# A change to a kernel

A Trainium2 kernel in Tile. Each change is traced through the code before it is run; then its result is given, and at the end why.

## The inputs

From the reference program:

~~~python
kernel_name = 'mk_metaformer_d2_conv_nhwc256_88efe6'
~~~

The reference program's inputs, by name, type and shape:

~~~text
x: float32 [2, 64, 64, 256]
L0_conv_qkv_w: float32 [256, 768]
L0_conv_qkv_b: float32 [768]
L0_conv_dw_w: float32 [3, 3, 1, 768]
L0_conv_dw_b: float32 [768]
L0_conv_off_pconv_w: float32 [8, 64, 64, 3, 3]
L0_conv_off_w: float32 [8, 18, 256]
L0_conv_off_b: float32 [8, 18]
L0_conv_mask_pconv_w: float32 [64, 64, 3, 3]
L0_conv_mask_w: float32 [9, 256]
L0_conv_mask_b: float32 [9]
L0_conv_proj_w: float32 [256, 256]
L0_conv_proj_b: float32 [256]
L0_ffn_W_gat: float32 [256, 16]
L0_ffn_att_src: float32 [4, 4]
L0_ffn_att_dst: float32 [4, 4]
L0_ffn_b_gat: float32 [16]
L0_ffn_ln_gamma: float32 [16]
L0_ffn_ln_beta: float32 [16]
L0_ffn_W1: float32 [4, 256, 512]
L0_ffn_b1: float32 [4, 512]
L0_ffn_W2: float32 [4, 512, 256]
L0_ffn_b2: float32 [4, 256]
L0_ffn_edge_index: int32 [2, 1048576]
L1_conv_Wq: float32 [256, 256]
L1_conv_bq: float32 [256]
L1_conv_Wk: float32 [256, 256]
L1_conv_bk: float32 [256]
L1_conv_Wv: float32 [256, 256]
L1_conv_bv: float32 [256]
L1_conv_Wo: float32 [256, 256]
L1_conv_bo: float32 [256]
L1_conv_logit_scale: float32 [8, 1, 1]
L1_conv_cpb_w1: float32 [2, 512]
L1_conv_cpb_b1: float32 [512]
L1_conv_cpb_w2: float32 [512, 8]
L1_ffn_gate_w: float32 [256, 8]
L1_ffn_gate_b: float32 [8]
L1_ffn_W1: float32 [8, 256, 512]
L1_ffn_b1: float32 [8, 512]
L1_ffn_W2: float32 [8, 512, 256]
L1_ffn_b2: float32 [8, 256]
~~~

## The kernel

This version passes the check below. Parts that the changes do not touch are left out, as marked.

~~~python
import math
from contextlib import ExitStack
import numpy as np
import concourse.bass as bass
import concourse.tile as tile
from concourse import bass_isa, mybir
from concourse._compat import with_exitstack
from concourse.bass import ds
from concourse.masks import make_identity
F32 = mybir.dt.float32
I32 = mybir.dt.int32
AF = mybir.ActivationFunctionType
ALU = mybir.AluOpType
AX = mybir.AxisListType
PSUM = bass.MemoryType.PSUM
DRAM = bass.MemoryType.DRAM
P = 128
B, H, W, C = 2, 64, 64, 256
# ... lines 19 to 21 left out
TPI = HW // P
CC = C // P
G, K, HC = 8, 9, 32
# ... lines 25 to 29 left out
E1 = 8
FF = 512
NF = FF // P
WH = 8
# ... lines 34 to 96 left out
    heads = (p[:, None] // HC == np.arange(4)[None]).astype(np.float32)
# ... lines 98 to 100 left out
    tri = (p[:, None] < p[None]).astype(np.float32)
    cst = np.concatenate([grid, heads, blocks, vmask, gbase, wm, tri], 1)
# ... lines 103 to 109 left out
class Net:
    def __init__(self, ctx, tc, I, out):
        self.tc, self.nc, self.I, self.out = tc, tc.nc, I, out
        self.const = ctx.enter_context(tc.tile_pool(name="const", bufs=1))
        nc = self.nc
        self.ident = self.const.tile([P, P], F32, name="ident")
# ... lines 116 to 122 left out
    def col(self, name, i=0):
        at = COL[name][0] + i
        return self.colt[:, at : at + 1]
    def row(self, name):
        at, w = ROW[name]
        return self.rowt[:, at : at + w]
    def cst(self, name):
        at, w = CST[name]
        return self.cstt[:, at : at + w]
    def layernorm(self, pool, xs, outs, eps):
        nc, n = self.nc, len(xs)
        mv = pool.tile([P, n, 2], F32, name="ln_mv")
        for i, x in enumerate(xs):
            st = pool.tile([P, 6], F32, name="ln_st")
            nc.vector.bn_stats(st, x)
            nc.vector.bn_aggr(mv[:, i, :], st)
        sd = pool.tile([P, n], F32, name="ln_sd")
        nc.vector.tensor_scalar(sd, mv[:, :, 1], eps, None, ALU.add)
        nc.scalar.activation(sd, sd, AF.Sqrt)
        nc.vector.reciprocal(sd, sd)
        for i, (x, o) in enumerate(zip(xs, outs)):
            nc.vector.tensor_scalar(o, x, mv[:, i, 0:1], sd[:, i : i + 1], ALU.subtract, ALU.mult)
# ... lines 145 to 154 left out
        tc, nc, I = self.tc, self.nc, self.I
# ... lines 156 to 159 left out
            pr = dp.tile([3 * C, B, H + 2, PW], F32, name="pr")
# ... lines 161 to 178 left out
                        ps = pp.tile([P, 4, P], F32, name="ps_t")
# ... lines 180 to 265 left out
                        ps = pp.tile([P, 4, P], F32, name="ps_t")
# ... lines 267 to 307 left out
                nc.vector.tensor_copy(sel[:, s, 4 * s : 4 * s + 4], self.cst("heads"))
# ... lines 309 to 410 left out
                red = one.tile([P, W], F32, name="red")
# ... lines 412 to 420 left out
                wy = two.tile([P, 3, 9 * W], F32, name="wy", tag="lk")
# ... lines 422 to 425 left out
                wt = one.tile([P, 3, 3, 9 * W], F32, name="wt")
# ... lines 427 to 447 left out
                wt = two.tile([P, 3, 3, K, W], F32, name="wt")
# ... lines 449 to 493 left out
    def project_out(self, od):
        tc, nc, I = self.tc, self.nc, self.I
        xv = I["x"].rearrange("(t p) c -> p t c", p=P)
        ov = od.rearrange("(t h b) x c -> b h x t c", h=2, b=B)
        with tc.tile_pool(name="po1", bufs=1) as one, tc.tile_pool(name="po2", bufs=3) as two, \
# ... lines 499 to 501 left out
            for t4 in range(0, NT, 4):
# ... lines 503 to 508 left out
                for i in range(4):
                    pso = pp.tile([P, CC, P], F32, name="ps_o")
                    for k in range(CC):
                        nc.tensor.transpose(pso[:, k, :], o[:, i, k * P : (k + 1) * P], self.ident)
                    oT = two.tile([P, CC, P], F32, name="oT")
# ... lines 514 to 518 left out
    def qkv_maps(self, b, sp, table):
        tc, nc, I = self.tc, self.nc, self.I
# ... lines 521 to 523 left out
        with tc.tile_pool(name="qkv1", bufs=1) as one, tc.tile_pool(name="qkv2", bufs=2) as two, \
                tc.tile_pool(name="qkvps", bufs=2, space=PSUM) as pp:
# ... lines 526 to 529 left out
            for t4 in range(0, TPI, 4):
                xt = two.tile([P, 4, C], F32, name="xt")
                nc.sync.dma_start(xt, xv[:, b * TPI + t4 : b * TPI + t4 + 4, :])
                xs = [xt[:, i, :] for i in range(4)]
                self.layernorm(two, xs, xs, 1e-6)
                for k in range(CC):
                    ps = pp.tile([P, 4, P], F32, name="ps_t")
# ... lines 537 to 539 left out
            def project(c):
                pad = two.tile([P, H + 2, PW], F32, name="pad")
                nc.gpsimd.memset(pad[:, 0, :], 0.0)
                nc.gpsimd.memset(pad[:, H + 1, :], 0.0)
                nc.gpsimd.memset(pad[:, 1 : H + 1, 0:1], 0.0)
                nc.gpsimd.memset(pad[:, 1 : H + 1, PW - 1 : PW], 0.0)
                for y in range(0, H, 8):
                    ps = pp.tile([P, 8, W], F32, name="ps_q")
                    for k in range(CC):
                        nc.tensor.matmul(
                            ps.rearrange("p a b -> p (a b)"),
                            lhsT=wq[:, k, c * P : (c + 1) * P],
                            rhs=xT[:, k, y * W : (y + 8) * W],
                            start=(k == 0),
                            stop=(k == CC - 1),
                        )
                    nc.scalar.activation(
                        pad[:, 1 + y : 9 + y, 1 : W + 1], ps, AF.Identity, bias=self.col("qkv_b", c)
                    )
                return pad
# ... lines 560 to 591 left out
    def offset_weights(self, pool):
        tc, nc, I = self.tc, self.nc, self.I
        wt = pool.tile([P, 9, NOM], F32, name="w_off")
# ... lines 595 to 598 left out
        with tc.tile_pool(name="offw", bufs=2) as wp, tc.tile_pool(name="offps", bufs=2, space=PSUM) as pp:
            wlo = wp.tile([64, NOM], F32, name="wlo", bufs=1)
            nc.sync.dma_start(wlo, I["off_wT"][0:64, :])
            for g in range(G + 1):
                n, at = (2 * K, g * 2 * K) if g < G else (K, NOFF)
                pc = wp.tile([64, 64, 9], F32, name="pc")
                nc.sync.dma_start(pc.rearrange("p a b -> p (a b)"), I["pconv"][g])
                ps = pp.tile([64, 9, n], F32, name="ps")
# ... lines 607 to 612 left out
    def sample_attention(self, b, sp, table, q0, q1, woff, woff1, gridb, od):
# ... lines 614 to 617 left out
        with tc.tile_pool(name="sa1", bufs=1) as one, tc.tile_pool(name="sa2", bufs=2) as two, \
                tc.tile_pool(name="sa3", bufs=3) as three, tc.tile_pool(name="saps", bufs=2, space=PSUM) as pp:
            for t4 in range(0, TPI, TC):
# ... lines 621 to 675 left out
                for i in range(TC):
# ... lines 677 to 685 left out
                    for g in range(G):
                        gt = three.tile([P, K, 4 * 2 * HC], F32, name="gt")
                        for k in range(K):
                            at = g * K + k
                            nc.gpsimd.indirect_dma_start(
                                out=gt[:, k, :], out_offset=None, in_=table,
                                in_offset=bass.IndirectOffsetOnAxis(ap=idx[:, i, at : at + 1], axis=0),
# ... lines 693 to 709 left out
                    red = two.tile([P, G], F32, name="red")
# ... lines 711 to 724 left out
    def gathered(self, od):
        tc, nc, I = self.tc, self.nc, self.I
        with tc.tile_pool(name="l0", bufs=1) as l0, tc.tile_pool(name="tables", bufs=1, space=DRAM) as dp:
# ... lines 728 to 730 left out
            for b in range(B):
                table = dp.tile([G * HW, 4 * 2 * HC], F32, name=f"table{b}")
                with tc.tile_pool(name=f"img{b}", bufs=1) as sp:
                    q0, q1 = self.qkv_maps(b, sp, table)
                    self.sample_attention(b, sp, table, q0, q1, woff, woff1, gridb, od)
    def attention0(self, far, od, sort):
        tc, nc = self.tc, self.nc
        with tc.tile_pool(name="l0d", bufs=1, space=DRAM) as dp:
# ... lines 739 to 749 left out
    def sort_edges(self, one):
        tc, nc, I = self.tc, self.nc, self.I
        es = I["edges"][0].rearrange("(p j) -> p j", p=P)
# ... lines 753 to 758 left out
        with tc.tile_pool(name="se1", bufs=1, side="right") as op, tc.tile_pool(name="se2", bufs=2, side="right") as wp, \
                tc.tile_pool(name="seps", bufs=1, space=PSUM) as pp:
            iota = op.tile([P, P], F32, name="iota")
# ... lines 762 to 768 left out
            for c0 in range(0, NCOL, CHUNK):
# ... lines 770 to 778 left out
                for k in range(CHUNK // SUBC):
                    part = wf[:, k * SUBC : (k + 1) * SUBC]
                    at = c0 // SUBC + k
# ... lines 782 to 827 left out
            top = op.tile([P, 1], F32, name="top")
# ... lines 829 to 832 left out
    def few_edges(self, acc, few, tsrc, tdst):
# ... lines 834 to 837 left out
        with tc.tile_pool(name="ed1", bufs=1) as ep, tc.tile_pool(name="ed", bufs=2) as wp, \
                tc.tile_pool(name="oh", bufs=4) as op, tc.tile_pool(name="edps", bufs=1, space=PSUM) as pp:
# ... lines 840 to 845 left out
            def edges(words, n, psf, start, stop):
# ... lines 847 to 864 left out
                for j in range(n):
                    nc.gpsimd.indirect_dma_start(
                        out=sg[:, j, :], out_offset=None, in_=tsrc,
                        in_offset=bass.IndirectOffsetOnAxis(ap=si[:, j : j + 1], axis=0),
                    )
                    nc.gpsimd.indirect_dma_start(
                        out=dg[:, j, :], out_offset=None, in_=tdst,
                        in_offset=bass.IndirectOffsetOnAxis(ap=di[:, j : j + 1], axis=0),
# ... lines 873 to 900 left out
            ps = pp.tile([P, 3, 512], F32, name="ps")
# ... lines 902 to 909 left out
                ps = pp.tile([P, 3, 512], F32, name="psl")
# ... lines 911 to 925 left out
    def router(self, gates):
        tc, nc, I = self.tc, self.nc, self.I
        with tc.tile_pool(name="rt", bufs=1) as one, tc.tile_pool(name="rtd", bufs=1, space=DRAM) as dp:
# ... lines 929 to 935 left out
            with tc.tile_pool(name="rh", bufs=2) as hp, tc.tile_pool(name="rhps", bufs=2, space=PSUM) as pp:
                wg = hp.tile([P, CC, HE], F32, name="wg", bufs=1)
                nc.sync.dma_start(wg, I["W_gat"].rearrange("(k p) n -> p k n", p=P))
                for t4 in range(0, NT, 4):
                    tn = hp.tile([P, 4, C], F32, name="tn")
                    self.layernorm(hp, [self.xr[:, t4 + i, :] for i in range(4)], [tn[:, i, :] for i in range(4)], 1e-5)
                    for k in range(CC):
                        ps = pp.tile([P, 4, P], F32, name="ps_t")
# ... lines 944 to 958 left out
                top = hp.tile([P, HEADS], F32, name="top", bufs=1)
# ... lines 960 to 972 left out
            with tc.tile_pool(name="late", bufs=1) as lp:
# ... lines 974 to 992 left out
            with tc.tile_pool(name="fin", bufs=1) as fp:
# ... lines 994 to 1003 left out
                bc = [P, NT, HEADS, E0]
# ... lines 1005 to 1017 left out
                sq = fp.tile([P, NT, HE], F32, name="sq")
# ... lines 1019 to 1038 left out
    def experts(self, n, w1, w2, b1, b2, gates):
        tc, nc = self.tc, self.nc
        TB = 4
        with tc.tile_pool(name="xw", bufs=2) as wp, tc.tile_pool(name="xh", bufs=2) as hp, \
                tc.tile_pool(name="xb", bufs=1) as bp, tc.tile_pool(name="xps", bufs=3, space=PSUM) as pp, \
                tc.tile_pool(name="xps1", bufs=1, space=PSUM) as pb:
# ... lines 1045 to 1079 left out
    def position_table(self, table):
        tc, nc, I = self.tc, self.nc, self.I
        n = (2 * WH - 1) ** 2
        with tc.tile_pool(name="pt", bufs=1) as cp, tc.tile_pool(name="ptps", bufs=2, space=PSUM) as pp:
# ... lines 1084 to 1091 left out
                ps = pp.tile([P, n], F32, name="ps")
# ... lines 1093 to 1101 left out
    def attention1_constants(self, one, table):
        tc, nc, I = self.tc, self.nc, self.I
# ... lines 1104 to 1107 left out
        k["gate"] = one.tile([P, CC, E1], F32, name="wgate")
        nc.sync.dma_start(k["gate"], I["gate_w"].rearrange("(k p) n -> p k n", p=P))
        k["scale"] = scale = one.tile([P, CC], F32, name="scale")
        at, w = COL["ls"]
# ... lines 1112 to 1118 left out
        k["fast"], k["slow"] = one.tile([1, 1], I32, name="fast"), one.tile([1, 1], I32, name="slow")
        nc.vector.tensor_scalar(k["fast"], most, 40.0, None, ALU.is_le)
        nc.vector.tensor_scalar(k["slow"], most, 40.0, None, ALU.is_gt)
        k["bias"] = bias = one.tile([P, 4, WH, 64], F32, name="bias")
        side = 2 * WH - 1
        for m in range(64):
            base = (WH - 1 - m // WH) * side + WH - 1 - m % WH
            src = bass.AP(table.tensor, table.offset + base, [[side * side, WH], [side, WH], [1, WH]])
            nc.sync.dma_start(bias[m : m + 1, 3].rearrange("p h (y x) -> p h y x", x=WH), src.unsqueeze(0))
        nc.sync.dma_start(bias[64:P, 3], bias[0:64, 3])
        wm = self.cst("wm").rearrange("p (k m) -> p k m", k=4)
        bc = [P, WH, 64]
        nc.vector.tensor_tensor(bias[:, 3], bias[:, 3], sh.unsqueeze(2).to_broadcast(bc), ALU.subtract)
        for kind in range(4):
            nc.vector.tensor_tensor(bias[:, kind], bias[:, 3], wm[:, kind : kind + 1, :].to_broadcast(bc), ALU.add)
        k["heads"] = one.tile([P, 32], F32, name="nsel")
        nc.vector.memset(k["heads"], 0.0)
        nc.vector.tensor_copy(k["heads"][:, 0:4], self.cst("heads"))
        wide = one.tile([P, P], F32, name="wide")
        nc.vector.memset(wide, 0.0)
        for i in range(2 * CC):
            to = wide[:, 32 * i : 32 * i + 4]
            if i < CC:
                nc.vector.tensor_scalar(to, self.cst("heads"), scale[:, i : i + 1], None, ALU.mult)
            else:
                nc.vector.tensor_copy(to, self.cst("heads"))
        k["spread"] = one.tile([P, P], F32, name="spread")
        k["bo"] = one.tile([P, C], F32, name="bo2")
        with tc.tile_pool(name="a1ps", bufs=1, space=PSUM) as pp:
            ps = pp.tile([P, P], F32, name="ps")
            nc.tensor.transpose(ps, wide, self.ident)
            nc.vector.tensor_copy(k["spread"], ps)
            pb = pp.tile([P, C], F32, name="pb")
            for c in range(CC):
                nc.tensor.matmul(
                    pb, lhsT=self.col("bv", c).to_broadcast([P, P]), rhs=k["Wo"][:, c, :],
                    start=(c == 0), stop=(c == CC - 1),
                )
            nc.vector.tensor_tensor(k["bo"], pb, self.row("bo"), ALU.add)
        k["v"] = [one.tile([P, WH, HC + 1], F32, name=f"v{i}") for i in range(2)]
        for v in k["v"]:
            nc.vector.memset(v, 1.0)
        return k
    def attention1(self, k, route):
        tc, nc = self.tc, self.nc
        fast = nc.values_load(k["fast"], min_val=0, max_val=1)
# ... lines 1165 to 1182 stand in the diff
            pv = ps.rearrange("p (y x) -> p y x", x=W)
            nc.scalar.copy(
                xw[:, k, 0:7].rearrange("p w y x -> p y w x"), pv[:, :, 4:60].rearrange("p y (w x) -> p y w x", w=7)
# ... lines 1186 to 1223 stand in the diff
                nc.tensor.matmul(
                    psv, lhsT=xwf[:, j, pr * P : (pr + 1) * P], rhs=k["Wv"][:, j, :], start=(j == 0), stop=(j == CC - 1)
# ... lines 1226 to 1259 stand in the diff
                    pst[:, c].rearrange("p w y x -> p (w y x)"), o[:, 4 * c : 4 * c + 4, :].rearrange("p h c -> p (h c)"),
                    self.ident,
                )
            x0 = 16 * pr + 4
            for c in range(CC):
                if pr < 3:
                    to = oT[:, c, :, x0 : x0 + 16].rearrange("p y (w x) -> p y w x", w=2)
                    nc.scalar.copy(to, pst[:, c].rearrange("p w y x -> p y w x"))
                else:
# ... lines 1269 to 1301 stand in the diff
            bias = one.tile([P, 4, WH, 64], F32, name="bias")
            with tc.tile_pool(name="cpb", bufs=2) as cp, tc.tile_pool(name="cpbps", bufs=2, space=PSUM) as pp, \
                    tc.tile_pool(name="cpbps1", bufs=1, space=PSUM) as pb:
                w1 = cp.tile([2, FF], F32, name="w1", bufs=1)
                nc.sync.dma_start(w1, I["cpb_w1"])
                w2 = cp.tile([P, NF, WH], F32, name="w2", bufs=1)
                nc.sync.dma_start(w2, I["cpb_w2"].rearrange("(f p) n -> p f n", p=P))
                co = cp.tile([2, 64 * 64], F32, name="co", bufs=1)
                nc.sync.dma_start(co, I["coords"])
                psb = pb.tile([P, 64, WH], F32, name="psb")
                for m8 in range(0, 64, 8):
                    hid = cp.tile([P, NF, 8, 64], F32, name="hid")
                    for f in range(NF):
                        ps = pp.tile([P, 512], F32, name="ps")
                        nc.tensor.matmul(
                            ps, lhsT=w1[:, f * P : (f + 1) * P], rhs=co[:, m8 * 64 : (m8 + 8) * 64], start=True, stop=True
                        )
                        nc.scalar.activation(
                            hid[:, f].rearrange("p a b -> p (a b)"), ps, AF.Relu, bias=self.col("cpb_b1", f)
# ... lines 1321 to 1326 left out
                                    start=(f == 0), stop=(f == NF - 1),
                                )
                b0 = cp.tile([P, WH, 64], F32, name="b0", bufs=1)
                nc.scalar.activation(b0.rearrange("p h m -> p m h"), psb, AF.Sigmoid)
                wm = self.cst("wm").rearrange("p (k m) -> p k m", k=4)
                for kind in range(4):
                    nc.vector.scalar_tensor_tensor(
                        bias[:, kind], b0, 16.0, wm[:, kind : kind + 1, :].to_broadcast([P, WH, 64]), ALU.mult, ALU.add
                    )
            with tc.tile_pool(name="s1", bufs=1) as s1, tc.tile_pool(name="s2", bufs=2) as s2, \
                    tc.tile_pool(name="ps2", bufs=2, space=PSUM) as pp, tc.tile_pool(name="ps1", bufs=1, space=PSUM) as pb:
                for b in range(B):
                    for wy in range(WH):
                        self.window_strip(b, wy, k, bias, route, s1, s2, pp, pb)
    def window_strip(self, b, wy, wt, bias, route, s1, s2, pp, pb):
        nc = self.nc
# ... lines 1343 to 1349 stand in the diff
            for c in range(CC):
                ps = pp.tile([P, S], F32, name="ps_m")
                for k in range(CC):
                    nc.tensor.matmul(
                        ps, lhsT=wt[name][:, k, c * P : (c + 1) * P], rhs=xwf[:, k, :], start=(k == 0), stop=(k == CC - 1)
                    )
                nc.scalar.activation(un[:, c, :], ps, AF.Identity, bias=self.col(bname, c))
                sq = s2.tile([P, S], F32, name="sq")
                nc.vector.tensor_tensor(sq, un[:, c, :], un[:, c, :], ALU.mult)
                pn = pp.tile([P, S], F32, name="ps_m")
                nc.tensor.matmul(pn, lhsT=self.cst("blocks"), rhs=sq, start=True, stop=True)
                nc.scalar.activation(sq, pn, AF.Sqrt)
                nc.vector.tensor_scalar(sq, sq, 1e-12, None, ALU.max)
                nc.vector.reciprocal(sq, sq)
                if name == "Wq":
                    nc.vector.scalar_tensor_tensor(
                        un[:, c, :], un[:, c, :], scale[:, c : c + 1], sq, ALU.mult, ALU.mult
                    )
                else:
                    nc.vector.tensor_tensor(un[:, c, :], un[:, c, :], sq, ALU.mult)
            qk.append(un)
        qn, kn = qk
        oT = s1.tile([P, CC, 8, W], F32, name="oT")
        for pr in range(4):
            psv = pb.tile([P, 2, C], F32, name="ps_v")
            for w in range(2):
                for k in range(CC):
                    win = xwf[:, k, (2 * pr + w) * 64 : (2 * pr + w + 1) * 64]
                    for half in range(2):
                        nc.tensor.matmul(
                            psv[64 * half : 64 * half + 64, w, :], lhsT=win, rhs=wt["Wv"][:, k, :],
# ... lines 1381 to 1383 left out
            nc.vector.tensor_tensor(vb, psv, self.row("bv").unsqueeze(1).to_broadcast([P, 2, C]), ALU.add)
            nc.gpsimd.tensor_tensor(vb, vb, self.cst("vmask").unsqueeze(1).to_broadcast([P, 2, C]), ALU.mult)
            pss = pb.tile([P, WH, 64], F32, name="ps_s")
            for c in range(CC):
                km = s2.tile([P, 2, 4, 64], F32, name="km")
                kw = kn[:, c, 2 * pr * 64 : (2 * pr + 2) * 64].rearrange("p (w m) -> p w m", w=2)
                for w in range(2):
                    nc.gpsimd.tensor_tensor(
                        km[:, w], kw[:, w : w + 1, :].to_broadcast([P, 4, 64]),
                        self.cst("heads").unsqueeze(2).to_broadcast([P, 4, 64]), ALU.mult,
                    )
                    nc.tensor.matmul(
                        pss[64 * w : 64 * w + 64, 4 * c : 4 * c + 4, :],
                        lhsT=qn[:, c, (2 * pr + w) * 64 : (2 * pr + w + 1) * 64],
                        rhs=km[:, w], start=True, stop=True,
                    )
            kind = 2 * (wy == WH - 1) + (pr == 3)
            s = s2.tile([P, WH, 64], F32, name="s")
            nc.vector.tensor_tensor(s, pss, bias[:, kind], ALU.add)
            red = s2.tile([P, WH], F32, name="red")
            bc = [P, WH, 64]
            nc.vector.tensor_reduce(red, s, AX.X, ALU.max)
            nc.vector.tensor_tensor(s, s, red.unsqueeze(2).to_broadcast(bc), ALU.subtract)
            nc.scalar.activation(s, s, AF.Exp)
            nc.vector.tensor_reduce(red, s, AX.X, ALU.add)
            nc.vector.reciprocal(red, red)
            nc.vector.tensor_tensor(s, s, red.unsqueeze(2).to_broadcast(bc), ALU.mult)
            pst = pp.tile([P, 4, P], F32, name="ps_t")
            for hp in range(4):
                nc.tensor.transpose(
                    pst[:, hp, :], s[:, 2 * hp : 2 * hp + 2, :].rearrange("p a b -> p (a b)"), self.ident
                )
            pT = s2.tile([P, 4, P], F32, name="pT")
            nc.scalar.copy(pT, pst)
            po = pb.tile([P, CC, 2, 64], F32, name="ps_o")
            for w in range(2):
                for hp in range(4):
                    nc.tensor.matmul(
                        po[64 * (hp % 2) : 64 * (hp % 2) + 64, hp // 2, w, :],
                        lhsT=vb[:, w, hp * 64 : (hp + 1) * 64], rhs=pT[:, hp, w * 64 : (w + 1) * 64],
                        start=True, stop=True,
                    )
            for c in range(CC):
                for w in range(2):
                    src = po[:, c, w, :].rearrange("p (y x) -> p y x", x=8)
                    x0 = 8 * (2 * pr + w) + 4
                    if x0 + 8 <= W:
                        nc.scalar.copy(oT[:, c, :, x0 : x0 + 8], src)
# ... lines 1432 to 1491 stand in the diff
        SP = mybir.EngineType.SP
        with tc.tile_pool(name="fe1", bufs=1) as one, tc.tile_pool(name="fed", bufs=1, space=DRAM) as dp:
            ys = dp.tile([NG * GS, C], F32, name="ys")
            used = one.tile([P, E1], F32, name="used")
            nc.vector.scalar_tensor_tensor(used, iota[:, 0:E1], -float(SLOTS), nxt, ALU.mult, ALU.add)
            ui = one.tile([P, E1], I32, name="ui")
            nc.vector.tensor_scalar(ui, used, float(GS - 1), None, ALU.add)
            nc.vector.tensor_scalar(ui, ui, GS.bit_length() - 1, None, ALU.logical_shift_right)
            cum = one.tile([P, E1 + 1], F32, name="cum")
            nc.vector.memset(cum[:, 0:1], 0.0)
            for e in range(E1):
                nc.vector.tensor_tensor(cum[:, e + 1 : e + 2], cum[:, e : e + 1], ui[:, e : e + 1], ALU.add)
            delta = one.tile([P, E1], F32, name="delta")
            nc.vector.tensor_scalar(delta, cum[:, 0:E1], float(GS), None, ALU.mult)
            nc.vector.scalar_tensor_tensor(delta, iota[:, 0:E1], -float(SLOTS), delta, ALU.mult, ALU.add)
            step = one.tile([P, E1], F32, name="step")
            nc.vector.tensor_copy(step[:, 0:1], delta[:, 0:1])
            nc.vector.tensor_tensor(step[:, 1:], delta[:, 1:], delta[:, : E1 - 1], ALU.subtract)
            sf = route["slot"].rearrange("p w t -> p (w t)")
            row = one.tile([P, 2 * NT], F32, name="row")
            ge = one.tile([P, 2 * NT], F32, name="ge")
            nc.vector.tensor_scalar(row, sf, step[:, 0:1], None, ALU.add)
            for e in range(1, E1):
                nc.vector.tensor_scalar(ge, sf, float(e * SLOTS), step[:, e : e + 1], ALU.is_ge, ALU.mult)
                nc.vector.tensor_tensor(row, row, ge, ALU.add)
            rowi = one.tile([P, 2, NT], I32, name="rowi")
            nc.vector.tensor_copy(rowi.rearrange("p w t -> p (w t)"), row)
            gi = one.tile([1, NG], F32, name="gi")
            last = one.tile([1, 1], F32, name="last")
            nc.vector.tensor_scalar(last, cum[0:1, E1 : E1 + 1], -1.0, None, ALU.add)
            nc.vector.tensor_scalar(gi, iota[0:1, 0:NG], last, None, ALU.min)
            ex = one.tile([1, NG], F32, name="ex")
            st = one.tile([1, NG], F32, name="st")
            nc.vector.memset(ex, 0.0)
            nc.vector.tensor_scalar(st, gi, float(GS), None, ALU.mult)
            gg = one.tile([1, NG], F32, name="gg")
            nc.vector.tensor_scalar(st, st, step[0:1, 0:1], None, ALU.subtract)
            for e in range(1, E1):
                nc.vector.tensor_scalar(gg, gi, cum[0:1, e : e + 1], None, ALU.is_ge)
                nc.vector.tensor_tensor(ex, ex, gg, ALU.add)
                nc.vector.tensor_scalar(gg, gg, step[0:1, e : e + 1], None, ALU.mult)
                nc.vector.tensor_tensor(st, st, gg, ALU.subtract)
            tab = one.tile([1, 2 * NG + E1], I32, name="tab")
            pairs = tab[:, 0 : 2 * NG].rearrange("p (n two) -> p two n", two=2)
            nc.vector.tensor_copy(pairs[:, 0], ex)
            nc.vector.tensor_copy(pairs[:, 1], st)
# ... lines 1538 to 1545 left out
            with tc.tile_pool(name="few", bufs=3) as wp, tc.tile_pool(name="feh", bufs=2) as hp, \
                    tc.tile_pool(name="feps", bufs=3, space=PSUM) as pp, tc.tile_pool(name="fept", bufs=2, space=PSUM) as pt:
# ... lines 1548 to 1588 left out
            with tc.tile_pool(name="fey", bufs=6) as yp:
                for t4 in range(0, NT, 4):
                    for t in range(t4, t4 + 4):
                        x = self.xr[:, t, :]
                        for w in range(2):
                            y = yp.tile([P, C], F32, name="yt")
                            nc.gpsimd.indirect_dma_start(
                                out=y, out_offset=None, in_=ys,
                                in_offset=bass.IndirectOffsetOnAxis(ap=rowi[:, w, t : t + 1], axis=0),
# ... lines 1598 to 1603 left out
def metaformer(ctx: ExitStack, tc: tile.TileContext, I, out):
    net = Net(ctx, tc, I, out)
    sep = ctx.enter_context(tc.tile_pool(name="sorted", bufs=1))
    sdp = ctx.enter_context(tc.tile_pool(name="sortedd", bufs=1, space=DRAM))
    one = (
        sep.tile([P, NT], F32, name="count"), sep.tile([P, FRONT], F32, name="front"),
        sdp.tile([P, NLEFT], F32, name="left"), sep.tile([1, 1], I32, name="rounds"),
    )
# ... lines 1612 to 1617 left out
    res = ctx.enter_context(tc.tile_pool(name="res", bufs=1))
    net.xr = res.tile([P, NT, C], F32, name="xr")
# ... lines 1620 to 1622 left out
    with tc.tile_pool(name="xtp", bufs=1) as xtp:
# ... lines 1624 to 1627 left out
    rp = ctx.enter_context(tc.tile_pool(name="route", bufs=1))
    xsd = ctx.enter_context(tc.tile_pool(name="xsd", bufs=1, space=DRAM))
    route = {
        "xs": xsd.tile([E1 * SLOTS, C], F32, name="xs"),
        "weight": rp.tile([P, NT, 2], F32, name="weight"), "slot": rp.tile([P, 2, NT], F32, name="slot"),
        "next": rp.tile([P, E1], F32, name="next"), "iota": rp.tile([P, 64], F32, name="iota"),
        "ones": rp.tile([P, P], F32, name="ones"),
# ... lines 1635 to 1637 left out
    tc.nc.vector.tensor_scalar(route["next"], route["iota"][:, 0:E1], float(SLOTS), None, ALU.mult)
    net.attention1(k1, route)
    net.few_experts(route, out.rearrange("(t p) c -> p t c", p=P))
def layout(a):
# ... lines 1642 to 1664 left out
    cst, coords, places = _shape_constants()
# ... lines 1666 to 1678 left out
def kernel(**inputs):
# ... lines 1680 to 1683 left out
    I = {
# ... lines 1685 to 1692 left out
~~~

## The check

Each version is built for the chip and then run in the instruction-level simulator with its race detector on. The run must end, and the outputs must be finite and agree with the reference within bounds. A version can fail by a data race, a semaphore race, a deadlock, NaN or inf, wrong values, a read of memory that it has not written, or a refusal by the build. The simulator fills memory that was never written with NaN and refuses most reads of bytes that still belong to an earlier tile. Tile gives a tile its slot at its first write; tiles of one tag take their slots in the order in which the code first writes them, while other ready work may be reordered; a deadlock over slots is found when the kernel is built. The race detector takes semaphore waits and drains, with what follows from them, as order. Queue order serves between TensorE's matmuls and transposes, except in the row-tile case below; on another engine it does not order a compute instruction's write after an earlier compute instruction's read, whatever the distance. It also counts as data races, when nothing orders them, two engines on one PSUM bank and 32-partition quadrant, reads included; two matmuls from different row tiles of one tiling mode into one bank and quadrant; and two Pool instructions in which different Q7 cores both read or both write the same 16 partitions, the cores being counted from each operand's start partition. A wait on an engine's compute instruction covers its earlier compute instructions. Most reads of SBUF or PSUM bytes last written under another tensor's name are refused, padding included.

## Change 1, to the kernel above

~~~diff
--- before.py
+++ after.py
@@ -1165,18 +1165,34 @@
         with tc.For_i(0, fast, 1):
             with tc.tile_pool(name="s1", bufs=1) as s1, tc.tile_pool(name="s2", bufs=2) as s2, \
                     tc.tile_pool(name="ps2", bufs=2, space=PSUM) as pp, tc.tile_pool(name="ps1", bufs=1, space=PSUM) as pb:
-                for b in range(B):
-                    for wy in range(WH):
-                        self.key_strip(b, wy, k, route, s1, s2, pp, pb)
+                strips = [
+                    {"wy": wy, "tiles": [b * TPI + (4 * wy + 2 + i) % TPI for i in range(4)]}
+                    for b in range(B) for wy in range(WH)
+                ]
+                n = len(strips)
+                for i in range(-1, n + 1):
+                    lanes = []
+                    if 0 <= i < n:
+                        lanes.append(self.key_windows(strips[i], k, s2, pp, pb))
+                    if i + 1 < n:
+                        lanes.append(self.key_norms(strips[i + 1], k, s1, s2, pp, pb))
+                    if i > 0:
+                        st = strips[i - 1]
+                        lanes.append(self.strip_end(st["tiles"], st["oT"], k, k["bo"], route, s2, pp, "ps_m"))
+                    steps = sorted(
+                        (((j + 0.5) / len(lane), m, j) for m, lane in enumerate(lanes) for j in range(len(lane)))
+                    )
+                    for _, m, j in steps:
+                        lanes[m][j]()
         slow = nc.values_load(k["slow"], min_val=0, max_val=1)
         with tc.For_i(0, slow, 1):
             self.attention1_any(k, route)
-    def strip_tokens(self, tiles, s1, s2, pp):
+    def strip_tokens(self, tiles, s1, s2, pp, xw):
         nc = self.nc
         xn = s2.tile([P, 4, C], F32, name="xn")
-        self.layernorm(s2, [self.xr[:, t, :] for t in tiles], [xn[:, i, :] for i in range(4)], 1e-6)
-        xw = s1.tile([P, CC, 8, 8, 8], F32, name="xw", bufs=2)
-        for k in range(CC):
+        def norm():
+            self.layernorm(s2, [self.xr[:, t, :] for t in tiles], [xn[:, i, :] for i in range(4)], 1e-6)
+        def turn(k):
             ps = pp.tile([P, 8 * W], F32, name="ps_t")
             for i in range(4):
                 nc.tensor.transpose(ps[:, i * P : (i + 1) * P], xn[:, i, k * P : (k + 1) * P], self.ident)
@@ -1186,38 +1202,50 @@
             )
             nc.vector.tensor_copy(xw[:, k, 7, :, 0:4], pv[:, :, 60:64])
             nc.vector.tensor_copy(xw[:, k, 7, :, 4:8], pv[:, :, 0:4])
-        return xw.rearrange("p k w y x -> p k (w y x)")
-    def key_strip(self, b, wy, k, route, s1, s2, pp, pb):
+        return [norm, lambda: turn(0), lambda: turn(1)]
+    def key_norms(self, st, k, s1, s2, pp, pb):
         nc = self.nc
         S = 8 * W
-        tiles = [b * TPI + (4 * wy + 2 + i) % TPI for i in range(4)]
-        xwf = self.strip_tokens(tiles, s1, s2, pp)
+        xw = s1.tile([P, CC, 8, 8, 8], F32, name="xw", bufs=2)
         un = s1.tile([P, 2, CC, S], F32, name="un", bufs=2)
-        pn = pb.tile([P, S], F32, name="ps_n")
-        for i, (name, bname) in enumerate((("Wq", "bq"), ("Wk", "bk"))):
-            for c in range(CC):
-                ps = pp.tile([P, S], F32, name="ps_m")
-                for j in range(CC):
-                    nc.tensor.matmul(
-                        ps, lhsT=k[name][:, j, c * P : (c + 1) * P], rhs=xwf[:, j, :], start=(j == 0), stop=(j == CC - 1)
-                    )
-                nc.scalar.activation(un[:, i, c, :], ps, AF.Identity, bias=self.col(bname, c))
-                sq = s2.tile([P, S], F32, name="sq")
-                nc.scalar.activation(sq, ps, AF.Square, bias=self.col(bname, c))
-                at = 32 * (2 * i + c)
-                nc.tensor.matmul(pn[at : at + 32, :], lhsT=k["heads"], rhs=sq, start=True, stop=True)
-        rn = s2.tile([P, S], F32, name="rn")
-        nc.scalar.activation(rn, pn, AF.Sqrt)
-        nc.vector.tensor_scalar(rn, rn, 1e-12, None, ALU.max)
-        nc.vector.reciprocal(rn, rn)
-        for i in range(2):
-            for c in range(CC):
-                at = 32 * (2 * i + c)
-                ps = pp.tile([P, S], F32, name="ps_m")
-                nc.tensor.matmul(ps, lhsT=k["spread"][at : at + 32, :], rhs=rn[at : at + 32, :], start=True, stop=True)
-                nc.vector.tensor_tensor(un[:, i, c, :], un[:, i, c, :], ps, ALU.mult)
-        oT = s1.tile([P, CC, 8, W], F32, name="oT", bufs=2)
-        for pr in range(4):
+        st["xw"] = xwf = xw.rearrange("p k w y x -> p k (w y x)")
+        st["un"] = un
+        steps = self.strip_tokens(st["tiles"], s1, s2, pp, xw)
+        sqs = []
+        def project(i, c):
+            name, bname = (("Wq", "bq"), ("Wk", "bk"))[i]
+            ps = pp.tile([P, S], F32, name="ps_m")
+            for j in range(CC):
+                nc.tensor.matmul(
+                    ps, lhsT=k[name][:, j, c * P : (c + 1) * P], rhs=xwf[:, j, :], start=(j == 0), stop=(j == CC - 1)
+                )
+            nc.scalar.activation(un[:, i, c, :], ps, AF.Identity, bias=self.col(bname, c))
+            sq = s2.tile([P, S], F32, name="sq", bufs=4)
+            nc.scalar.activation(sq, ps, AF.Square, bias=self.col(bname, c))
+            sqs.append(sq)
+        def squares():
+            pn = pb.tile([P, S], F32, name="ps_n")
+            for q in range(4):
+                nc.tensor.matmul(pn[32 * q : 32 * q + 32, :], lhsT=k["heads"], rhs=sqs[q], start=True, stop=True)
+            rn = s2.tile([P, S], F32, name="rn")
+            nc.scalar.activation(rn, pn, AF.Sqrt)
+            nc.vector.tensor_scalar(rn, rn, 1e-12, None, ALU.max)
+            nc.vector.reciprocal(rn, rn)
+            st["rn"] = rn
+        def spread(i, c):
+            at = 32 * (2 * i + c)
+            ps = pp.tile([P, S], F32, name="ps_m")
+            nc.tensor.matmul(ps, lhsT=k["spread"][at : at + 32, :], rhs=st["rn"][at : at + 32, :], start=True, stop=True)
+            nc.vector.tensor_tensor(un[:, i, c, :], un[:, i, c, :], ps, ALU.mult)
+        pairs = [(i, c) for i in range(2) for c in range(CC)]
+        steps += [lambda p=p: project(*p) for p in pairs] + [squares] + [lambda p=p: spread(*p) for p in pairs]
+        return steps
+    def key_windows(self, st, k, s2, pp, pb):
+        nc = self.nc
+        wy, xwf, un = st["wy"], st["xw"], st["un"]
+        st["oT"] = oT = s2.tile([P, CC, 8, W], F32, name="oT")
+        es, os = {}, {}
+        def logits(pr):
             v = k["v"][pr % 2]
             psv = pp.tile([P, C], F32, name="ps_v", tag="ps_m")
             for j in range(CC):
@@ -1226,34 +1254,32 @@
                 )
             nc.scalar.copy(v[:, :, 0:HC], psv.rearrange("p (h c) -> p h c", h=WH))
             pss = pb.tile([P, WH, 64], F32, name="ps_s")
-            for c in range(CC):
-                qm = s2.tile([P, 2, 4, 64], F32, name="qm")
-                qw = un[:, 0, c, pr * P : (pr + 1) * P].rearrange("p (w n) -> p w n", w=2)
-                for w in range(2):
-                    nc.gpsimd.tensor_tensor(
-                        qm[:, w], qw[:, w : w + 1, :].to_broadcast([P, 4, 64]),
-                        self.cst("heads").unsqueeze(2).to_broadcast([P, 4, 64]), ALU.mult,
-                    )
-                    nc.tensor.matmul(
-                        pss[64 * w : 64 * w + 64, 4 * c : 4 * c + 4, :],
-                        lhsT=un[:, 1, c, (2 * pr + w) * 64 : (2 * pr + w + 1) * 64], rhs=qm[:, w], start=True, stop=True,
-                    )
+            for h in range(4):
+                ch = slice(HC * h, HC * h + HC)
+                for c in range(CC):
+                    for w in range(2):
+                        win = slice((2 * pr + w) * 64, (2 * pr + w + 1) * 64)
+                        nc.tensor.matmul(
+                            pss[64 * w : 64 * w + 64, 4 * c + h, :], lhsT=un[ch, 1, c, win], rhs=un[ch, 0, c, win],
+                            start=True, stop=True,
+                        )
             kind = 2 * (wy == WH - 1) + (pr == 3)
-            e = s2.tile([P, WH, 64], F32, name="e")
+            es[pr] = e = s2.tile([P, WH, 64], F32, name="e")
             nc.vector.tensor_tensor(e, pss, k["bias"][:, kind], ALU.add)
             nc.scalar.activation(e, e, AF.Exp)
-            po = pb.tile([P, 2, 512], F32, name="ps_o")
-            o = s2.tile([P, WH, HC], F32, name="o")
+        def mix(pr):
+            v, e = k["v"][pr % 2], es[pr]
+            po = pb.tile([P, WH, HC + 1], F32, name="ps_o", bufs=2)
+            os[pr] = o = s2.tile([P, WH, HC], F32, name="o")
             rs = s2.tile([P, WH], F32, name="rs")
-            for w in range(2):
-                part = slice(64 * w, 64 * w + 64)
-                pw = po[part, w, 0 : WH * (HC + 1)].rearrange("p (h c) -> p h c", h=WH)
-                for h in range(WH):
-                    nc.tensor.matmul(pw[:, h, :], lhsT=e[part, h, :], rhs=v[part, h, :], start=True, stop=True)
-                nc.vector.reciprocal(rs[part], pw[:, :, HC])
-                nc.vector.tensor_tensor(
-                    o[part], pw[:, :, 0:HC], rs[part].unsqueeze(2).to_broadcast([64, WH, HC]), ALU.mult
-                )
+            for h in range(WH):
+                for w in range(2):
+                    part = slice(64 * w, 64 * w + 64)
+                    nc.tensor.matmul(po[part, h, :], lhsT=e[part, h, :], rhs=v[part, h, :], start=True, stop=True)
+            nc.vector.reciprocal(rs, po[:, :, HC])
+            nc.vector.tensor_tensor(o, po[:, :, 0:HC], rs.unsqueeze(2).to_broadcast([P, WH, HC]), ALU.mult)
+        def turn(pr):
+            o = os[pr]
             pst = pp.tile([P, CC, 2, 8, 8], F32, name="ps_ot", tag="ps_t")
             for c in range(CC):
                 nc.tensor.transpose(
@@ -1269,33 +1295,43 @@
                     nc.scalar.copy(oT[:, c, :, x0 : x0 + 8], pst[:, c, 0])
                     nc.scalar.copy(oT[:, c, :, x0 + 8 : W], pst[:, c, 1, :, 0:4])
                     nc.scalar.copy(oT[:, c, :, 0:4], pst[:, c, 1, :, 4:8])
-        self.strip_end(tiles, oT, k, k["bo"], route, s2, pp, pb, "ps_m")
-    def strip_end(self, tiles, oT, k, bo, route, s2, pp, pb, tag):
+        return [
+            lambda s=s, pr=pr: s(pr)
+            for n in range(6) for pr, s in ((n, logits), (n - 1, mix), (n - 2, turn)) if 0 <= pr < 4
+        ]
+    def strip_end(self, tiles, oT, k, bo, route, s2, pp, tag):
         nc = self.nc
-        for i, t in enumerate(tiles):
+        tn = s2.tile([P, 4, C], F32, name="tn")
+        box = {}
+        def out(i):
             ps = pp.tile([P, C], F32, name="ps_y", tag=tag)
             for c in range(CC):
                 nc.tensor.matmul(
                     ps, lhsT=oT[:, c, 2 * i : 2 * i + 2, :].rearrange("p a b -> p (a b)"), rhs=k["Wo"][:, c, :],
                     start=(c == 0), stop=(c == CC - 1),
                 )
-            x = self.xr[:, t, :]
+            x = self.xr[:, tiles[i], :]
             nc.vector.tensor_tensor(x, x, ps, ALU.add)
             nc.vector.tensor_tensor(x, x, bo, ALU.add)
-        tn = s2.tile([P, 4, C], F32, name="tn")
-        self.layernorm(s2, [self.xr[:, t, :] for t in tiles], [tn[:, i, :] for i in range(4)], 1e-5)
-        psl = pp.tile([P, 4, E1], F32, name="ps_l", tag=tag)
-        for i in range(4):
-            ps = pp.tile([P, CC, P], F32, name="ps_t")
-            for j in range(CC):
-                nc.tensor.transpose(ps[:, j, :], tn[:, i, j * P : (j + 1) * P], self.ident)
-            tT = s2.tile([P, CC, P], F32, name="tT")
-            nc.scalar.copy(tT, ps)
-            for j in range(CC):
-                nc.tensor.matmul(
-                    psl[:, i, :], lhsT=tT[:, j, :], rhs=k["gate"][:, j, :], start=(j == 0), stop=(j == CC - 1)
-                )
-        self.send(route, tn, tiles, psl, s2, pp, tag)
+        def norm():
+            self.layernorm(s2, [self.xr[:, t, :] for t in tiles], [tn[:, i, :] for i in range(4)], 1e-5)
+        def gate():
+            psl = pp.tile([P, 4, E1], F32, name="ps_l", tag=tag)
+            tTs = []
+            for i in range(4):
+                ps = pp.tile([P, CC, P], F32, name="ps_t")
+                for j in range(CC):
+                    nc.tensor.transpose(ps[:, j, :], tn[:, i, j * P : (j + 1) * P], self.ident)
+                tT = s2.tile([P, CC, P], F32, name="tT")
+                nc.scalar.copy(tT, ps)
+                for j in range(CC):
+                    nc.tensor.matmul(
+                        psl[:, i, :], lhsT=tT[:, j, :], rhs=k["gate"][:, j, :], start=(j == 0), stop=(j == CC - 1)
+                    )
+            g = s2.tile([P, 4, E1], F32, name="g")
+            nc.vector.tensor_tensor(g, psl, self.row("gate_b").unsqueeze(1).to_broadcast([P, 4, E1]), ALU.add)
+            box["g"] = g
+        return [lambda i=i: out(i) for i in range(4)] + [norm, gate] + self.send(route, tn, tiles, box, s2, pp, tag)
     def attention1_any(self, k, route):
         tc, nc, I = self.tc, self.nc, self.I
         with tc.tile_pool(name="a2", bufs=1) as one:
@@ -1343,7 +1379,10 @@
         S = 8 * W
         scale = wt["scale"]
         tiles = [b * TPI + (4 * wy + 2 + i) % TPI for i in range(4)]
-        xwf = self.strip_tokens(tiles, s1, s2, pp)
+        xw = s1.tile([P, CC, 8, 8, 8], F32, name="xw", bufs=2)
+        for step in self.strip_tokens(tiles, s1, s2, pp, xw):
+            step()
+        xwf = xw.rearrange("p k w y x -> p k (w y x)")
         qk = []
         for name, bname in (("Wq", "bq"), ("Wk", "bk")):
             un = s1.tile([P, CC, S], F32, name="u" + name)
@@ -1432,60 +1471,62 @@
                     else:
                         nc.scalar.copy(oT[:, c, :, x0:W], src[:, :, 0:4])
                         nc.scalar.copy(oT[:, c, :, 0:4], src[:, :, 4:8])
-        self.strip_end(tiles, oT, wt, self.row("bo"), route, s2, pp, pb, "ps_m")
-    def send(self, route, tn, tiles, psl, s2, pp, tag):
+        for step in self.strip_end(tiles, oT, wt, self.row("bo"), route, s2, pp, "ps_m"):
+            step()
+    def send(self, route, tn, tiles, box, s2, pp, tag):
         nc = self.nc
         bc = [P, 4, E1]
-        t0 = tiles[0]
-        g = s2.tile(bc, F32, name="g")
-        red = s2.tile([P, 4], F32, name="gred")
-        nc.vector.tensor_tensor(g, psl, self.row("gate_b").unsqueeze(1).to_broadcast(bc), ALU.add)
-        nc.vector.tensor_reduce(red, g, AX.X, ALU.max)
-        nc.vector.tensor_tensor(g, g, red.unsqueeze(2).to_broadcast(bc), ALU.subtract)
-        nc.scalar.activation(g, g, AF.Exp)
-        nc.vector.tensor_reduce(red, g, AX.X, ALU.add)
-        nc.vector.reciprocal(red, red)
-        nc.vector.tensor_tensor(g, g, red.unsqueeze(2).to_broadcast(bc), ALU.mult)
-        top = s2.tile(bc, F32, name="gtop")
-        at = s2.tile(bc, mybir.dt.uint32, name="gat")
-        for i, t in enumerate(tiles):
-            nc.vector.max(top[:, i, :], g[:, i, :])
-            nc.vector.max_index(at[:, i, :], top[:, i, :], g[:, i, :])
-            nc.vector.tensor_copy(route["weight"][:, t, :], top[:, i, 0:2])
-        atf = s2.tile([P, 4, 2], F32, name="gatf")
-        nc.vector.tensor_copy(atf, at[:, :, 0:2])
-        hot = s2.tile([P, 2, 4, E1], F32, name="hot")
-        for w in range(2):
+        def choose():
+            g = box["g"]
+            red = s2.tile([P, 4], F32, name="gred")
+            nc.vector.tensor_reduce(red, g, AX.X, ALU.max)
+            nc.vector.tensor_tensor(g, g, red.unsqueeze(2).to_broadcast(bc), ALU.subtract)
+            nc.scalar.activation(g, g, AF.Exp)
+            nc.vector.tensor_reduce(red, g, AX.X, ALU.add)
+            nc.vector.reciprocal(red, red)
+            nc.vector.tensor_tensor(g, g, red.unsqueeze(2).to_broadcast(bc), ALU.mult)
+            top = s2.tile(bc, F32, name="gtop")
+            at = s2.tile(bc, mybir.dt.uint32, name="gat")
+            for i, t in enumerate(tiles):
+                nc.vector.max(top[:, i, :], g[:, i, :])
+                nc.vector.max_index(at[:, i, :], top[:, i, :], g[:, i, :])
+                nc.vector.tensor_copy(route["weight"][:, t, :], top[:, i, 0:2])
+            atf = s2.tile([P, 4, 2], F32, name="gatf")
+            nc.vector.tensor_copy(atf, at[:, :, 0:2])
+            box["hot"] = hot = s2.tile([P, 2, 4, E1], F32, name="hot")
+            for w in range(2):
+                nc.vector.tensor_tensor(
+                    hot[:, w], route["iota"][:, 0:E1].unsqueeze(1).to_broadcast(bc),
+                    atf[:, :, w : w + 1].to_broadcast(bc), ALU.is_equal,
+                )
+            box["both"] = both = s2.tile(bc, F32, name="both")
+            nc.vector.tensor_tensor(both, hot[:, 0], hot[:, 1], ALU.add)
+        def place():
+            hot, bf = box["hot"], box["both"].rearrange("p a b -> p (a b)")
+            ps = pp.tile([P, 2, 4, E1], F32, name="ps_c", tag=tag)
+            nc.tensor.matmul(ps[:, 0].rearrange("p a b -> p (a b)"), lhsT=self.cst("tri"), rhs=bf, start=True, stop=True)
+            nc.tensor.matmul(ps[:, 1].rearrange("p a b -> p (a b)"), lhsT=route["ones"], rhs=bf, start=True, stop=True)
+            run = s2.tile([P, 5, E1], F32, name="run")
+            nc.vector.tensor_copy(run[:, 0], route["next"])
+            for i in range(4):
+                nc.vector.tensor_tensor(run[:, i + 1], run[:, i], ps[:, 1, i], ALU.add)
+            nc.vector.tensor_copy(route["next"], run[:, 4])
+            nc.vector.tensor_tensor(run[:, 0:4], run[:, 0:4], ps[:, 0], ALU.add)
             nc.vector.tensor_tensor(
-                hot[:, w], route["iota"][:, 0:E1].unsqueeze(1).to_broadcast(bc),
-                atf[:, :, w : w + 1].to_broadcast(bc), ALU.is_equal,
+                hot, hot, run[:, 0:4].unsqueeze(1).to_broadcast([P, 2, 4, E1]), ALU.mult
             )
-        both = s2.tile(bc, F32, name="both")
-        nc.vector.tensor_tensor(both, hot[:, 0], hot[:, 1], ALU.add)
-        bf = both.rearrange("p a b -> p (a b)")
-        ps = pp.tile([P, 2, 4, E1], F32, name="ps_c", tag=tag)
-        nc.tensor.matmul(ps[:, 0].rearrange("p a b -> p (a b)"), lhsT=self.cst("tri"), rhs=bf, start=True, stop=True)
-        nc.tensor.matmul(ps[:, 1].rearrange("p a b -> p (a b)"), lhsT=route["ones"], rhs=bf, start=True, stop=True)
-        run = s2.tile([P, 5, E1], F32, name="run")
-        nc.vector.tensor_copy(run[:, 0], route["next"])
-        for i in range(4):
-            nc.vector.tensor_tensor(run[:, i + 1], run[:, i], ps[:, 1, i], ALU.add)
-        nc.vector.tensor_copy(route["next"], run[:, 4])
-        nc.vector.tensor_tensor(run[:, 0:4], run[:, 0:4], ps[:, 0], ALU.add)
-        nc.vector.tensor_tensor(
-            hot, hot, run[:, 0:4].unsqueeze(1).to_broadcast([P, 2, 4, E1]), ALU.mult
-        )
-        slot = s2.tile([P, 2, 4], F32, name="slotf")
-        nc.vector.tensor_reduce(slot.rearrange("p w t -> p (w t)"), hot.rearrange("p w t e -> p (w t) e"), AX.X, ALU.add)
-        sloti = s2.tile([P, 2, 4], I32, name="sloti")
-        nc.vector.tensor_copy(sloti, slot)
-        for i, t in enumerate(tiles):
-            nc.vector.tensor_copy(route["slot"][:, :, t], slot[:, :, i])
-            for w in range(2):
-                nc.gpsimd.indirect_dma_start(
-                    out=route["xs"], out_offset=bass.IndirectOffsetOnAxis(ap=sloti[:, w, i : i + 1], axis=0),
-                    in_=tn[:, i, :], in_offset=None,
-                )
+            slot = s2.tile([P, 2, 4], F32, name="slotf")
+            nc.vector.tensor_reduce(slot.rearrange("p w t -> p (w t)"), hot.rearrange("p w t e -> p (w t) e"), AX.X, ALU.add)
+            sloti = s2.tile([P, 2, 4], I32, name="sloti")
+            nc.vector.tensor_copy(sloti, slot)
+            for i, t in enumerate(tiles):
+                nc.vector.tensor_copy(route["slot"][:, :, t], slot[:, :, i])
+                for w in range(2):
+                    nc.gpsimd.indirect_dma_start(
+                        out=route["xs"], out_offset=bass.IndirectOffsetOnAxis(ap=sloti[:, w, i : i + 1], axis=0),
+                        in_=tn[:, i, :], in_offset=None,
+                    )
+        return [choose, place]
     def few_experts(self, route, out):
         tc, nc, I = self.tc, self.nc, self.I
         xs, nxt, iota = route["xs"], route["next"], route["iota"]
~~~

### Trace

1. The hunks, in order.
- `attention1`: the strip loop becomes three lanes (`key_windows`, `key_norms`, `strip_end`) merged by `sorted`; pools unchanged.
- `strip_tokens`: takes `xw`, returns `norm` and two `turn` steps; tag `ps_t`.
- `key_norms`: `sq` gets `bufs=4`; the four `pn` matmuls move into `squares`; `spread` is a step; tags `ps_m`, `ps_n`.
- `key_windows` head: `oT` moves to `s2` (2 slots).
- `logits`: `qm` and its GpSimd ops go; matmuls use 32-partition slices `un[ch, ...]` into `pss`.
- `mix`: `po` goes from `[P, 2, 512]` to `[P, WH, HC + 1]`, `bufs=2`; loops become h outer, w inner; one reciprocal and one multiply over 128 partitions.
- `strip_end`: steps `out`, `norm`, `gate`; `g` is formed in `gate`.
- `window_strip`: allocates `xw`, runs the steps in sequence.
- `send`: split into `choose` and `place`.

2. PSUM banks in the fast path. `pp`: `ps_t` 2 × 1 bank, `ps_m` 2 × 1 bank. `pb`: `ps_n` 1; `ps_s` is 8·64·4 = 2048 B, 1 bank; `ps_o` is 8·33·4 = 1056 B, padded to one bank, times 2. Total 4 + 1 + 1 + 2 = 8 of 8. The old `ps_o` also took 2 banks, so the count stays at 8 and fits. In SBUF `sq` gains 4 KiB per partition, `qm` (2 × 2 KiB) leaves, `oT` only changes pool.

3. Merge order on a middle trip. Lane 0 has 12 steps: L0, L1, M0, L2, M1, T0, L3, M2, T1, M3, T2, T3 (L logits, M mix, T turn). Lane 1 has 3 + 4 + 1 + 4 = 12. Lane 2 has 4 + 2 + 2 = 8. Keys (j + 0.5)/len rise with j, so each lane keeps its own order. `st["rn"]`, `sqs`, `box`, `es`, `os` are set before use. At i = −1 only lane 1 runs; at i = 16 only lane 2 runs, on strip 15.

4. Can slots deadlock?
- `ps_m`: each tile is written and read within one step. `psl` in `gate` is now consumed there into `g`, with only `ps_t` tiles in between.
- `sq`: four live until `squares`, four slots. The slow path keeps its own pool.
- `e`: e0 is written in L0, e1 in L1, M0 reads e0, then L2 writes e2. Two slots serve.
- `o`: o0 in M0, o1 in M1, T0 reads o0, then M2. Two serve.
- `oT`: strip i is first written in T0 of trip i while strip i−1 is read by `out`; strip i+1 needs a slot only in trip i+1, after those reads.
- `xw`, `un`: strip i read and strip i+1 written in trip i, `bufs=2`.
- `tn`: written and last read in one trip.
No tile needs a slot held by a later reader.

5. Does `k["v"][pr % 2]` get overwritten early? L0 writes v0, L1 v1, M0 reads v0, L2 rewrites v0, M1 reads v1, L3 rewrites v1. Each read precedes the rewrite in program order, and Tile tracks that dependency. Column `HC` keeps the `memset` 1.0.

6. Is the new `logits` arithmetic the old one? Old: K = 128 with `q` masked by `heads` to 32 channels. New: K = 32 over `ch = slice(32h, 32h + 32)`, output `pss[64w : 64w + 64, 4c + h, :]`, 64 keys by 64 queries. The sum is the same, the columns are disjoint, and each matmul has `start=True, stop=True`. The Trainium skill, "PSUM — Partial Sum Buffer", says the first-matmul flag clears bits and leaves data, so earlier blocks survive. Operands start at partitions 0, 32, 64, 96, and outputs at 0 or 64. The Trainium skill, "TensorE: Matmul & The Clock Gate", gives those as the tile positions, so the operands are legal.

7. Do those matmuls collide in PSUM? `pss` is a single bank. All 16 have tile shape 32 rows by 64 columns, one tiling mode.
- h = 0 (rows 0–31): c0w0 to partitions 0–63, columns 0–63; c0w1 to 64–127, the same columns; c1w0 to 0–63, columns 256–319; c1w1 to 64–127.
- h = 1 (rows 32–63): c0w0 to partitions 0–63, columns 64–127.
So the h = 0, c1w0 matmul and the h = 1, c0w0 matmul write quadrants 0 and 1 of the same bank from row tiles 0 and 32, two instructions apart. The same recurs at h = 1→2 and h = 2→3.

8. Does anything order them? Both are TensorE instructions on one tile. Tile gives two TensorE instructions queue order only, and the check states that queue order does not serve across row tiles. Between them stands only another matmul; the first other-engine access, `nc.vector.tensor_tensor(e, pss, ...)`, comes after all 16. The inputs `un` were finished by `spread` on the prior trip, so any wait on them is a wait on VectorE, not on a matmul. The removed `nc.gpsimd.tensor_tensor(qm...)` fed matmuls that all used 128 rows, one row tile. The PSUM page warns that different row tiles may not reach one bank at once and that disjoint columns still collide. The check counts this pair as a data race. It arises in L0 of trip i = 0.

9. Does `mix` repeat this? For w = 0 the rows are 0–63 and the output `po[0:64]`; for w = 1 the rows are 64–127 and the output `po[64:128]`. One bank, but quadrants 0–1 against 2–3, and each quadrant is written from one row tile only. The rule needs bank and quadrant in common, so this pair is clear. `rs` and `o` are VectorE reads after all 16 matmuls, covering all 1056 B written.

10. `squares` and `spread`, which run earlier at i = −1. `squares` uses 128 rows, four column tiles, distinct quadrants of `pn`, with `q = 2i + c` matching the old `at`. `spread` uses row tiles 0, 32, 64, 96, each into its own `ps_m` tile. Consecutive ones take different banks; a reused slot waits on the VectorE reader, which waited on the earlier matmul.

11. The rest. `out` for strip i−1 rewrites `xr` tiles (4wy + 2 + i) mod 32, while `norm` reads those of strip i+1; the sets are disjoint. `place` runs once per trip, so `route["next"]` advances in strip order. The slow path runs the same instructions in sequence.

12. Which branch runs? `fast` is `most <= 40.0`; the lines that form `most` are left out. The new `logits` executes only in the fast loop.

13. Weighing. Space, slots, step order and values close. The one fault is in steps 7–8: matmuls from four row tiles into the single bank of `pss` with no wait, present on every schedule once the fast loop runs. The riskiest unknown is the branch. The forecast is a data race on `pss` in the first `logits`.

Verdict before the run: it fails with a data race (chance of passing: 6 in 100).

### Result

The version failed with a data race.

~~~text
PsumBankConflict: PSUM bank conflict (core 0): PE WRITE(ps_s_45211) and the earlier PE WRITE(ps_s_45211) both use PSUM bank 5, partitions 0-31, and nothing orders them: the earlier instruction is PE instruction #12497 and engine PE is only synchronized with PE instructions through #12492. PSUM collision: two Tensor Engine matmuls from different row tiles (stationary operands at SBUF partitions 0 and 32, tiling mode 32x64) write the same PSUM bank quadrant (partitions 0-63 and 0-63) without ordering. The PE array runs different row tiles of one tiling mode concurrently; on trn2 this is NRT error 1004 (PSUM_COLLISION) at 4 or more fp32 columns per matmul and silently wrong sums at 1-2 columns.
Prior Instruction I-45214 :  PE Matmult wait:S[DVE_49]>=7859 out=[dt.float32@ps_s_45211_set+256:[[512, 64], [1, 64]]] in=[dt.float32@un_45119_set+512:[[2048, 32], [1, 64]], dt.float32@un_45119_set+1536:[[2048, 32], [1, 64]]] start_tensor_calc=True stop_tensor_calc=True tile_size=(32, 64) tile_position=(0, 0) 
Current Instruction I-45216 :  PE Matmult out=[dt.float32@ps_s_45211_set+64:[[512, 64], [1, 64]]] in=[dt.float32@un_45119_set+65536:[[2048, 32], [1, 64]], dt.float32@un_45119_set+66560:[[2048, 32], [1, 64]]] start_tensor_calc=True stop_tensor_calc=True tile_size=(32, 64) tile_position=(32, 0) 
~~~

## Trying a fix

Steps 7 and 8 found this. I-45214 is the `h = 0`, `c = 1`, `w = 0` matmul (offset +256, tile position (0, 0)); I-45216 is `h = 1`, `c = 0`, `w = 0` (+64, (32, 0)). Both write bank 5, partitions 0-63, of `ps_s_45211`. Each `h` needs its own `pss` tile.

~~~diff
--- before.py
+++ after.py
@@ -1254,6 +1254,10 @@
                 )
             nc.scalar.copy(v[:, :, 0:HC], psv.rearrange("p (h c) -> p h c", h=WH))
-            pss = pb.tile([P, WH, 64], F32, name="ps_s")
+            kind = 2 * (wy == WH - 1) + (pr == 3)
+            es[pr] = e = s2.tile([P, WH, 64], F32, name="e")
+            eh = e.rearrange("p (c h) n -> p c h n", c=CC)
+            bh = k["bias"][:, kind].rearrange("p (c h) n -> p c h n", c=CC)
             for h in range(4):
+                pss = pb.tile([P, CC, 64], F32, name="ps_s")
                 ch = slice(HC * h, HC * h + HC)
                 for c in range(CC):
@@ -1261,10 +1265,8 @@
                         win = slice((2 * pr + w) * 64, (2 * pr + w + 1) * 64)
                         nc.tensor.matmul(
-                            pss[64 * w : 64 * w + 64, 4 * c + h, :], lhsT=un[ch, 1, c, win], rhs=un[ch, 0, c, win],
+                            pss[64 * w : 64 * w + 64, c, :], lhsT=un[ch, 1, c, win], rhs=un[ch, 0, c, win],
                             start=True, stop=True,
                         )
-            kind = 2 * (wy == WH - 1) + (pr == 3)
-            es[pr] = e = s2.tile([P, WH, 64], F32, name="e")
-            nc.vector.tensor_tensor(e, pss, k["bias"][:, kind], ALU.add)
+                nc.vector.tensor_tensor(eh[:, :, h], pss, bh[:, :, h], ALU.add)
             nc.scalar.activation(e, e, AF.Exp)
         def mix(pr):
~~~

`ps_s` keeps one slot, so the first matmul of row tile `h + 1` waits for the VectorE add that read tile `h`, and that add waited for its four matmuls. Banks stay at 8 of 8, and `e` still fills heads `4 * c + h` before `Exp`. New risks are the strided head views and more waits; each tile is consumed before the next is written, so no slot cycle appears. A second fault hidden behind this one weighs most. Chance of passing: 86 in 100.

The patched version passed the check.

The run confirms that the reported race is gone and that the head views and slots pass the check; the patched version was not run on a chip. The patch cures the fault: `ps_s` keeps one slot, so the next row tile's first matmul waits for the VectorE add. It gives up overlap between row tiles and splits one add into four. "Each `h` needs its own `pss` tile" is too strong: a wait between matmuls of different row tiles would serve, and so would a different bank for each.

## Why change 1 failed

The deciding rule stands in the message and in the Trainium skill, "PSUM — Partial Sum Buffer": matmuls from different row tiles of one tiling mode may not write one bank and quadrant unordered, whatever their columns. A chip would be harmed too: at 64 columns that page gives error 1004. The passing kernel wrote the same bank with 128-row operands, a single row tile, where queue order serves.

The trace in hindsight. Steps 7 and 8 decided it and named the reported pair in advance. Step 12 rested on the left-out lines that form `most`; the message settles the doubt, since 32x64 matmuls reading `un` into `ps_s` exist only in the fast loop. The patched version leaves `mix`, `squares` and `spread` unchanged and still gives `ps_s` one bank, so the bank count of step 2 and steps 9 and 10 hold for the check. The trace named no second fault, and the run showed none.

To carry over. When a change cuts a matmul's contraction into partition slices such as `un[ch, ...]`, list each matmul's operand start partition and its output bank and quadrant. Matmuls from different row tiles of one tiling mode that write one bank and quadrant with only queue order between them can collide, even at disjoint columns.
